# A change to a kernel

A Trainium2 kernel in raw Bass. Each change is traced through the code before it is run; then its result is given, and at the end why.

## The inputs

From the reference program:

~~~python
kernel_name = 'mk_decoder_postln_d1_seqx_r2_85cf12'
~~~

The reference program's inputs, by name, type and shape:

~~~text
x: float32 [8, 512, 512]
ctx_1024: float32 [8, 512, 512]
L0_attn_w_attn: float32 [1024, 512]
L0_attn_b_attn: float32 [1024]
L0_attn_w_k2: float32 [512, 512]
L0_attn_b_k2: float32 [512]
L0_attn_w_proj: float32 [512, 512]
L0_attn_b_proj: float32 [512]
L0_xattn_Wv: float32 [32, 32]
L0_xattn_Wk: float32 [32, 32]
L0_xattn_Wq: float32 [32, 32]
L0_xattn_Wo: float32 [512, 512]
L0_xattn_bo: float32 [512]
L0_ffn_gate_w: float32 [512, 8]
L0_ffn_w0: float32 [512, 512]
L0_ffn_b0: float32 [512]
L0_ffn_w1: float32 [512, 512]
L0_ffn_b1: float32 [512]
~~~

## The kernel

This version passes the check below. Parts that the changes do not touch are left out, as marked.

~~~python
from contextlib import ExitStack
import numpy as np
import concourse.bass as bass
from concourse import mybir
F32 = mybir.dt.float32
F32R = mybir.dt.float32r
BF16 = mybir.dt.bfloat16
ALU = mybir.AluOpType
ACT = mybir.ActivationFunctionType
AX = mybir.AxisListType.X
BATCH, SEQ, DIM, HEADS, EXPERTS = 8, 512, 512, 16, 8
P = 128
HEAD_DIM = DIM // HEADS
TILES = SEQ // P
# ... lines 15 to 26 stand in the diff
class Program:
    ENGINES = ("tensor", "vector", "scalar", "gpsimd", "sync")
    def __init__(self, nc, ctx):
        self.nc, self.ctx = nc, ctx
        self.queue = {e: [] for e in self.ENGINES}
        self.waited = {e: {} for e in self.ENGINES}
    def flag(self, name):
        return Flag(self.ctx.enter_context(self.nc.semaphore(name)))
    def put(self, engine, build, waits=(), flag=None, by=1):
        seen, need = self.waited[engine], {}
        for w in waits:
            if w is not None and seen.get(w[0], 0) < w[1]:
                need[w[0]] = max(need.get(w[0], 0), w[1])
        seen.update(need)
        self.queue[engine].append((list(need.items()), build, flag, by))
        if flag is None:
            return None
        flag.count += by
        return (flag, flag.count)
    def emit(self, engine, eng):
        for need, build, flag, by in self.queue[engine]:
# ... lines 48 to 50 left out
            if flag is not None:
                ins.then_inc(flag.sem, by)
# ... lines 53 to 55 left out
        prog = Program(nc, sems)
# ... lines 57 to 69 left out
class Shared:
    def __init__(self, nc, ctx, prog):
        def sb(name, shape, dt=F32):
            return ctx.enter_context(nc.sbuf_tensor(name, shape, dt))
        self.bank = [ctx.enter_context(nc.psum_tensor(f"bank{i}", [P, 512], F32)) for i in range(8)]
        self.bank_read = [None] * 8
        self.ident = sb("ident", [P, P])
        self.identb = sb("identb", [P, P], BF16)
        self.future = sb("future", [P, P], BF16)
        self.ones = sb("ones", [P, HEAD_DIM])
        self.prog, self.pool_last = prog, None
        self.wall = []
# ... lines 82 to 87 left out
        const = self.pool["const"]
# ... lines 89 to 96 left out
        self.const = on_pool(self, lambda e: e.affine_select(
            out=self.future[:, :], in_=self.future[:, :], compare_op=ALU.is_ge, fill=NEG, base=0,
            pattern=[[-1, P]], channel_multiplier=1), [], const)
# ... lines 100 to 107 left out
def chain(*gens):
    for gen in gens:
        yield from gen
def run(gen):
    for _ in gen:
        pass
def on_pool(sh, build, waits, flag):
    sh.pool_last = sh.prog.put("gpsimd", build, waits=[*waits, sh.pool_last], flag=flag)
    return sh.pool_last
def split(prog, engine_hi, hi, lo, x, waits, flag, act_flag=None):
    if engine_hi == "scalar":
        got = prog.put("scalar", lambda e: e.activation(hi, x, ACT.Copy), waits=waits, flag=act_flag)
    else:
        got = prog.put("vector", lambda e: e.tensor_copy(hi, x), waits=waits, flag=flag)
    return prog.put("vector", lambda e: e.tensor_tensor(lo, x, hi.bitcast(F32), ALU.subtract),
                    waits=[*waits, got], flag=flag)
class Banks:
    def __init__(self, *numbers):
        self.idle = list(numbers)
    def turn(self):
        self.idle.append(self.idle.pop(0))
        return self.idle[-1]
# ... lines 130 to 133 left out
class Stacks:
    def __init__(self, nc, ctx, prog, name, operands, ring):
        self.prog, self.ring = prog, ring
# ... lines 137 to 139 left out
        self.ready = {}
        self.read = [None] * ring
    def load(self, group, stage, staged):
        slot = group % self.ring
        dst, flag = self.tile[slot], self.landed[slot]
        h = HEAD_DIM
        for j in range(PER):
            rows = slice(h * j, h * j + h)
            for band, first, step in ((0, 0, 2), (1, 1, 1), (2, 0, 3)):
                src = stage[rows, first:first + step + 1:step, :]
                out = dst[h * band:h * band + h, :, j, :].bitcast(F32)
                got = self.prog.put("sync", lambda e, src=src, out=out: e.dma_start(out, src),
                                    waits=[staged, self.read[slot]], flag=flag, by=16)
        self.ready[group] = got
        return got
def softmax_attention(sh, prog, stacks, group, kt, causal, scale, ptile, p_free, p_ready):
    slot = group % stacks.ring
    first = kt * P if causal else 0
    q0 = min(first, SEQ - 256)
    for j in range(PER):
        b = 2 + sh.st_next
        sh.st_next ^= 1
        bank = sh.bank[b]
        kq = stacks.tile[slot]
        done = prog.put("tensor", lambda e, bank=bank, j=j: e.matmul(
            bank[:, 0:SEQ - q0], kq[0:98, 1, j, kt * P:kt * P + P], kq[0:98, 0, j, q0:SEQ],
            start=True, stop=True),
            waits=[stacks.ready[group], sh.shift_ready[group], sh.bank_read[b]], flag=sh.pe["scores_t"])
        if kt == TILES - 1 and j == PER - 1:
            stacks.read[slot] = done
        got = prog.put("scalar", lambda e, bank=bank, j=j: e.activation(
            ptile[:, j, 0:SEQ - first], bank[:, first - q0:SEQ - q0], ACT.Exp, scale=scale),
            waits=[done, p_free], flag=sh.act["exp"])
        sh.bank_read[b] = got
        if j < PER - 1:
            yield (SEQ - q0) / 2.4
    if causal:
        got = on_pool(sh, lambda e: e.affine_select(
            out=ptile[:, :, 0:P], in_=ptile[:, :, 0:P], compare_op=ALU.is_ge, fill=0.0, base=0,
            pattern=[[0, PER], [1, P]], channel_multiplier=-1), [got], sh.pool["mask"])
    p_ready[(group, kt)] = got
    yield (SEQ - q0) / 2.4
def weighted_sum(sh, prog, ptile, ready, v, v_ready, kt, causal, out_bank, flag):
    first = kt * P if causal else 0
    for j in range(PER):
        rows = slice(HEAD_DIM * j, HEAD_DIM * j + HEAD_DIM)
        got = prog.put("tensor", lambda e, j=j, rows=rows: e.matmul(
            sh.bank[out_bank][rows, first:SEQ], v(j), ptile[:, j, 0:SEQ - first],
            start=(kt == 0), stop=(kt == TILES - 1), skip_group_check=True),
            waits=[ready, v_ready, sh.bank_read[out_bank] if kt == 0 else None], flag=flag)
    return got
def head_max(sh, prog, stacks, group, j, causal):
    slot, m = group % stacks.ring, sh.negmax[group % 2]
    kq = stacks.tile[slot]
    for qt in range(TILES):
        b = sh.sm_next
        sh.sm_next ^= 1
        bank = sh.bank[b]
        keys = P * (qt + 1) if causal else SEQ
        done = prog.put("tensor", lambda e, bank=bank, qt=qt, keys=keys: e.matmul(
            bank[:, 0:max(keys, 256)], kq[0:96, 0, j, qt * P:qt * P + P], kq[0:96, 1, j, 0:max(keys, 256)],
            start=True, stop=not causal, skip_group_check=True),
            waits=[stacks.ready[group], sh.bank_read[b]], flag=sh.pe["scores"])
        if causal:
            done = prog.put("tensor", lambda e, bank=bank, qt=qt: e.matmul(
                bank[:, qt * P:qt * P + P], sh.identb[:, :], sh.future[:, :],
                start=False, stop=True, skip_group_check=True),
                waits=[sh.const], flag=sh.pe["scores"])
        col = j * TILES + qt
        got = prog.put("vector", lambda e, bank=bank, keys=keys, col=col: e.reduce_max(
            m[:, col:col + 1], bank[:, 0:keys], AX, negate=True),
            waits=[done, sh.negmax_read[group % 2]], flag=sh.dve["max"])
        sh.bank_read[b] = got
        yield max(keys, 256) / 2.4 + (60 if causal else 0)
    sh.maxed[group] = got
def shift_rows(sh, prog, stacks, group, maxed, bank):
    m, hl, slot = sh.negmax[group % 2], sh.shift[group % 2], group % stacks.ring
    n = PER * TILES
    done = prog.put("tensor", lambda e: e.transpose(sh.bank[bank][0:n, 0:P], m[:, :], sh.ident[:, :]),
                    waits=[maxed, sh.const, sh.bank_read[bank]], flag=sh.pe["small_t"])
# ... lines 220 to 222 left out
    hi = prog.put("scalar", lambda e: e.activation(hl[:, 0, :].bitcast(F32R), x, ACT.Copy),
                  waits=[done, free], flag=sh.act["misc"])
    lo = prog.put("vector", lambda e: e.tensor_tensor(hl[:, 1, :].bitcast(F32R), x, hl[:, 0, :], ALU.subtract),
                  waits=[hi, free], flag=sh.dve["misc"])
    sh.bank_read[bank] = lo
    for part in range(2):
        row = stacks.tile[slot][96 + part:97 + part, 0, :, :].rearrange("p j (t q) -> p (j t) q", q=P)
        got = prog.put("sync", lambda e, row=row, part=part: e.dma_start(row.bitcast(F32), hl[:, part, :]),
# ... lines 231 to 241 stand in the diff
                      sh.wall, sh.pool["const"])
    return got
class LayerNorm:
    def __init__(self, nc, ctx, sh, prog, name):
        sb = lambda n, s: ctx.enter_context(nc.sbuf_tensor(f"{name}_{n}", s, F32))
        self.sh, self.prog = sh, prog
# ... lines 248 to 251 left out
    def statistics(self, k, r, ready):
        put, flag = self.prog.put, self.sh.dve["ln"]
        g = put("vector", lambda e: e.bn_stats(self.stats[:, k, :], r), waits=[ready, self.applied, *self.sh.wall],
                flag=flag)
        self.last = put("vector", lambda e: e.bn_aggr(self.mv[:, k, :], self.stats[:, k, :]), waits=[g], flag=flag)
    def scales(self):
        put, flag = self.prog.put, self.sh.dve["ln"]
        g = put("vector", lambda e: e.tensor_scalar(self.rstd[:, :], self.mv[:, :, 1], EPS, None, ALU.add),
                waits=[self.last], flag=flag)
        g = on_pool(self.sh, lambda e: e.tensor_tensor(self.rstd[:, :], self.rstd[:, :], self.power[:, :], ALU.pow),
                    [g], self.sh.pool["mask"])
        self.ready = put("vector", lambda e: e.scalar_tensor_tensor(
            out=self.shift[:, :], in0=self.mv[:, :, 0], scalar=-1.0, in1=self.rstd[:, :],
            op0=ALU.mult, op1=ALU.mult), waits=[g], flag=flag)
    def apply(self, k, out, r, waits=()):
        self.applied = self.prog.put("scalar", lambda e: e.activation(
            out, r, ACT.Identity, bias=self.shift[:, k:k + 1], scale=self.rstd[:, k:k + 1]),
            waits=[self.ready, *waits], flag=self.sh.act["ln"])
        return self.applied
def matmul3(prog, out, pairs, waits, flag, start=True, stop=True):
    passes = [(a[x], b[y]) for a, b in pairs for x, y in ((0, 0), (1, 0), (0, 1))]
    for i, (a, b) in enumerate(passes):
        got = prog.put("tensor", lambda e, a=a, b=b, i=i: e.matmul(
            out, a, b, start=start and i == 0, stop=stop and i == len(passes) - 1),
            waits=waits, flag=flag if i == len(passes) - 1 else None)
# ... lines 277 to 279 left out
def load_split_weights(prog, sh, raw, raw_flags, jobs):
    free, got = [None] * len(raw), {}
    for i, (key, hi, lo, src) in enumerate(jobs):
# ... lines 283 to 285 left out
        landed = prog.put("sync", lambda e, tile=tile, src=src: e.dma_start(tile, src),
                          waits=[free[r], *sh.wall], flag=raw_flags[r], by=16)
        got[key] = split(prog, "vector", hi, lo, tile, [landed, *sh.wall], sh.dve["split"])
        free[r] = got[key]
    return got, free
def self_softmax_phase(nc, ctx, prog, sh, t):
    sb = lambda name, shape, dt=F32: ctx.enter_context(nc.sbuf_tensor(name, shape, dt))
    put = prog.put
# ... lines 294 to 296 left out
    xt_lo = [sb(f"xt_lo{i}", [P, GROUPS, SEQ], F32R) for i in range(2)]
    raw = [sb(f"raw{i}", [P, SEQ]) for i in range(2)]
    raw_landed = [prog.flag(f"raw_landed{i}") for i in range(2)]
# ... lines 300 to 309 stand in the diff
    bias_landed = prog.flag("bqk_landed")
    ones_ready = open_softmax(nc, ctx, prog, sh, stacks, "self")
    Y, L, dense = 4, 5, Banks(6, 7)
    bias_ready = put("sync", lambda e: e.dma_start(bias[:, :], t["b_attn"]), flag=bias_landed, by=16)
# ... lines 314 to 318 left out
    def load_xt(b, c):
        r = c % 2
        landed = put("sync", lambda e: e.dma_start(raw[r][:, :], t["x_t"][b, c * P:c * P + P, :]),
                     waits=[raw_free[r]], flag=raw_landed[r], by=16)
# ... lines 323 to 326 left out
    def project(g, which):
        b, h = divmod(g, GROUPS)
        bank, st = dense.hold(), stage[g % 2]
# ... lines 330 to 332 left out
        done = yield from matmul3(prog, sh.bank[bank][:, :], pairs, [w_all, xt_ready[b], sh.bank_read[bank]], sh.pe["dense"])
# ... lines 334 to 339 left out
        sh.bank_read[bank] = x
        dense.release(bank)
        if which == 0:
            out = qa[g % 2]
            got = put("vector", lambda e: e.scalar_tensor_tensor(
                out=out[:, :], in0=lo, scalar=LEAK, in1=lo, op0=ALU.mult, op1=ALU.min),
                waits=[x, qa_free[g % 2]], flag=sh.dve["misc"])
            qa_free[g % 2] = put("sync", lambda e: e.dma_start(t["qa"][b, h * P:h * P + P, :], out[:, :]),
                                 waits=[got], flag=qa_stored[g % 2], by=16)
# ... lines 349 to 352 left out
        yield 3 * SEQ / 2.4
    stage_free = [None, None]
    v_ready, v_free = {}, [None, None]
    def load_v(g):
        b, h = divmod(g, GROUPS)
# ... lines 358 to 398 stand in the diff
            shift_rows(sh, prog, stacks, g, sh.maxed[g], dense.turn())
            yield 53
    for c in range(GROUPS):
        load_xt(0, c)
    put("tensor", lambda e: e.nop(), waits=[ones_ready])
    for g in range(2):
        run(project(g, 0))
        run(project(g, 1))
# ... lines 407 to 416 stand in the diff
                load_xt(nb, (g % GROUPS) * 2 + kt - 2)
            if kt == 1 and 1 <= g and g + 1 < NG:
# ... lines 419 to 430 stand in the diff
def self_memory_phase(nc, ctx, prog, sh, t):
    sb = lambda name, shape, dt=F32: ctx.enter_context(nc.sbuf_tensor(name, shape, dt))
    put = prog.put
# ... lines 434 to 436 left out
    xt_hi = [sb(f"mxt_hi{i}", [P, GROUPS, SEQ], F32R) for i in range(2)]
    xt_lo = [sb(f"mxt_lo{i}", [P, GROUPS, SEQ], F32R) for i in range(2)]
    raw = [sb(f"mraw{i}", [P, SEQ]) for i in range(2)]
# ... lines 440 to 446 stand in the diff
    y = [sb(f"y{i}", [P, GROUPS, SEQ]) for i in range(2)]
    xr = sb("mxr", [P, TILES, DIM])
    xr_ready = [None]
    ln = LayerNorm(nc, ctx, sh, prog, "ln1")
# ... lines 451 to 455 left out
    Y2, dense = 4, Banks(5, 6, 7)
    wall = sh.wall
    put("sync", lambda e: e.dma_start(b2[:, :], t["b_k2"]), waits=wall, flag=small, by=16)
# ... lines 459 to 462 left out
    b2_ready = put("vector", lambda e: e.tensor_scalar(b2c[:, :], b2[:, :], kscale, None, ALU.mult),
                   waits=[small_ready], flag=sh.dve["misc"])
# ... lines 465 to 470 left out
    def load_xt(b, c):
        r = c % 2
        landed = put("sync", lambda e: e.dma_start(raw[r][:, :], t["x_t"][b, c * P:c * P + P, :]),
                     waits=[raw_free[r]], flag=raw_landed[r], by=16)
# ... lines 475 to 480 left out
        bank = dense.hold()
        pairs = [((w_hi[:, c, h * P:h * P + P], w_lo[:, c, h * P:h * P + P]),
                  (xt_hi[b % 2][:, c, :], xt_lo[b % 2][:, c, :])) for c in range(GROUPS)]
        done = yield from matmul3(prog, sh.bank[bank][:, :], pairs, [w_all, xt_ready[b], sh.bank_read[bank]], sh.pe["dense"])
# ... lines 485 to 492 left out
        sh.bank_read[bank] = th
# ... lines 494 to 502 left out
    y_ready, y_free, xs_ready, xs_free = {}, [None] * 3, {}, [None] * 2
    def load_y(g):
        b, h = divmod(g, GROUPS)
        ry = g % 3
        y_ready[g] = put("sync", lambda e: e.dma_start(y_ar[ry][:, :], t["y_ar"][b, h * P:h * P + P, :]),
                         waits=[y_free[ry], *wall], flag=y_landed[ry], by=16)
        r = g % 2
        cols = slice(h * P, h * P + P)
        body = t["x"][b, 1:1 + (TILES - 1) * P, cols].rearrange("(k p) d -> p k d", p=P)
        put("sync", lambda e: e.dma_start(xs[r][:, 0:TILES - 1, :], body),
            waits=[xs_free[r], xs_zero], flag=xs_landed[r], by=16)
        rest = t["x"][b, 1 + (TILES - 1) * P:SEQ, cols]
        xs_ready[g] = put("sync", lambda e: e.dma_start(xs[r][0:P - 1, TILES - 1, :], rest),
                          waits=[xs_free[r]], flag=xs_landed[r], by=16)
    e_ready, e_free = {}, [None] * 2
    def values(g):
        bank = dense.turn()
        for k in range(TILES):
            done = put("tensor", lambda e, k=k: e.transpose(
                sh.bank[bank][:, k * P:k * P + P], y_ar[g % 3][:, k * P:k * P + P], sh.ident[:, :]),
                waits=[y_ready[g], sh.bank_read[bank]], flag=sh.pe["small_t"])
        e_ready[g] = put("vector", lambda e: e.tensor_tensor(
            ev[g % 2][:, :, :].rearrange("p k d -> p (k d)"), xs[g % 2][:, :, :].rearrange("p k d -> p (k d)"),
            sh.bank[bank][:, :], ALU.subtract),
# ... lines 527 to 536 stand in the diff
            b = st_next[0]
            st_next[0] = (b + 1) % 4
            done = put("tensor", lambda e, b=b, j=j: e.matmul(
                sh.bank[b][:, 0:SEQ - q0], kq[0:96, 1, j, first:first + P], kq[0:96, 0, j, q0:SEQ],
                start=True, stop=True),
                waits=[stacks.ready[g], sh.bank_read[b]], flag=sh.pe["scores_t"])
            got = put("scalar", lambda e, b=b, j=j: e.activation(
                mt[u][:, j, 0:SEQ - first], sh.bank[b][:, first - q0:SEQ - q0], ACT.Copy, scale=0.5 * SCALE_SELF),
                waits=[done, m_free[u], *wall], flag=sh.act["exp"])
# ... lines 546 to 548 left out
        if kt == TILES - 1:
            stacks.read[slot] = done
        m_ready[(g, kt)] = on_pool(sh, lambda e: e.affine_select(
            out=mt[u][:, :, 0:P], in_=mt[u][:, :, 0:P], compare_op=ALU.is_ge, fill=0.0, base=-1,
            pattern=[[0, PER], [1, P]], channel_multiplier=-1), [got], sh.pool["mask"])
        yield (SEQ - q0) / 2.4
# ... lines 555 to 561 stand in the diff
        m_free[u] = got
        yield PER * (SEQ - kt * P) / 2.4
        if kt < TILES - 1:
            return
        e_free[g % 2] = got
        n = put("vector", lambda e: e.tensor_tensor(y[b % 2][:, h, :], sh.bank[Y2][:, :], y_ar[g % 3][:, :], ALU.add),
                waits=[got, y_ready[g], ysum_free[b % 2], *wall], flag=sh.dve["norm"])
        sh.bank_read[Y2] = y_free[g % 3] = ysum_ready[b] = n
    xr_free = [None]
    def project_out(b, k):
        bank = dense.hold()
        x = xr[:, k, :]
        if k == 0:
            xr_ready[0] = put("sync", lambda e: e.dma_start(
                xr[:, :, :], t["x"][b].rearrange("(k p) d -> p k d", p=P)),
                waits=[xr_free[0], *wall], flag=xr_landed, by=16)
        for c in range(GROUPS):
            done = put("tensor", lambda e, c=c: e.matmul(
                sh.bank[bank][:, :], y[b % 2][:, c, k * P:k * P + P], wp[:, c, :],
                start=(c == 0), stop=(c == GROUPS - 1)),
                waits=[ysum_ready[b], small_ready, sh.bank_read[bank]], flag=sh.pe["dense"])
            if c < GROUPS - 1:
                yield 4 * SEQ / 2.4
        if k == TILES - 1:
            ysum_free[b % 2] = done
        got = put("vector", lambda e: e.scalar_tensor_tensor(
            out=x, in0=bproj[:, :], scalar=2.0, in1=x, op0=ALU.mult, op1=ALU.add),
            waits=[xr_ready[0], small_ready], flag=sh.dve["misc"])
        got = put("vector", lambda e: e.tensor_tensor(x, sh.bank[bank][:, :], x, ALU.add),
                  waits=[done, got], flag=sh.dve["misc"])
        sh.bank_read[bank] = got
        dense.release(bank)
        ln.statistics(k, x, got)
        yield 4 * SEQ / 2.4
        if k < TILES - 1:
            return
        ln.scales()
        for i in range(TILES):
            got = ln.apply(i, xr[:, i, :], xr[:, i, :])
            yield 1
        xr_free[0] = put("sync", lambda e: e.dma_start(t["x1"][b].rearrange("(k p) d -> p k d", p=P), xr[:, :, :]),
                         waits=[got], flag=x1_stored, by=16)
    for c in range(GROUPS):
        load_xt(0, c)
# ... lines 606 to 612 stand in the diff
            if kt == 0 and g + 1 < NG:
                load_y(g + 1)
            if b + 1 < BATCH and kt >= 2 and h < 2:
# ... lines 616 to 628 stand in the diff
                                      *stacks.landed, *raw_landed, *y_landed, *xs_landed, xr_landed, x1_stored,
                                      qa_landed, small) if f.count]
def cross_phase(nc, ctx, prog, sh, t):
    sb = lambda name, shape, dt=F32: ctx.enter_context(nc.sbuf_tensor(name, shape, dt))
    put = prog.put
    wall = sh.wall
    wo = sb("wo", [P, GROUPS, DIM])
# ... lines 636 to 641 left out
    bo = sb("bo", [P, DIM])
    be = sb("bias_exp", [P, 2, DIM])
    raw = [sb(f"craw{i}", [P, SEQ]) for i in range(2)]
# ... lines 645 to 656 stand in the diff
    x2 = sb("x2", [P, TILES, DIM])
    x2t_hi, x2t_lo = sb("x2t_hi", [P, GROUPS, SEQ], F32R), sb("x2t_lo", [P, GROUPS, SEQ], F32R)
# ... lines 659 to 670 left out
    Y, L, dense = 4, 5, Banks(6, 7)
    zero = on_pool(sh, lambda e: e.memset(fold[:, :, :], 0.0), wall, sh.pool["const"])
    for i, name in enumerate(("wq", "wk", "wv")):
        for j in range(PER):
            d = slice(HEAD_DIM * j, HEAD_DIM * j + HEAD_DIM)
            put("sync", lambda e, i=i, d=d, name=name: e.dma_start(fold[d, i, d], t[name]),
                waits=[zero, *wall], flag=small, by=16)
# ... lines 678 to 682 left out
    bank = dense.turn()
    done = put("tensor", lambda e, bank=bank: e.matmul(sh.bank[bank][:, 0:P], fold[:, 0, :], fold[:, 1, :],
                                                       start=True, stop=True),
               waits=[small_ready, *wall], flag=sh.pe["dense"])
    a_ready = split(prog, "vector", a_hi[:, :], a_lo[:, :], sh.bank[bank][:, 0:P], [done, *wall], sh.dve["split"])
    sh.bank_read[bank] = a_ready
    raw_free = [None, None]
    for c in range(GROUPS):
        bank, r = dense.turn(), c % 2
        landed = put("sync", lambda e, r=r, c=c: e.dma_start(raw[r][:, :], t["wo_t"][c * P:c * P + P, :]),
                     waits=[raw_free[r], *wall], flag=raw_landed[r], by=16)
        done = put("tensor", lambda e, bank=bank, r=r: e.matmul(sh.bank[bank][:, :], fold[:, 2, :], raw[r][:, :],
                                                                start=True, stop=True),
                   waits=[small_ready, landed, sh.bank_read[bank]], flag=sh.pe["dense"])
# ... lines 697 to 699 left out
        sh.bank_read[bank] = wo_ready
# ... lines 701 to 715 left out
    v_ready, v_free = {}, [None, None]
# ... lines 717 to 722 left out
    def load_values(g):
        b, h = divmod(g, GROUPS)
        src = t["ctx"][b].rearrange("(k p) d -> p k d", p=P)[:, :, h * P:h * P + P]
        v_ready[g] = put("sync", lambda e: e.dma_start(v[g % 2][:, :, :], src), waits=[v_free[g % 2], *wall],
                         flag=v_landed[g % 2], by=16)
    def queries(g):
        b, h = divmod(g, GROUPS)
        bank = dense.turn()
        for k in range(TILES):
            done = put("tensor", lambda e, k=k: e.transpose(
                sh.bank[bank][:, k * P:k * P + P], x1[b % 2][:, k, h * P:h * P + P], sh.ident[:, :]),
                waits=[x1_ready[b], sh.bank_read[bank]], flag=sh.pe["small_t"])
        x1_used[b] = done
        got = put("scalar", lambda e: e.activation(x1t[:, 0, :], sh.bank[bank][:, :], ACT.Copy),
                  waits=[done, x1t_free[0], *wall], flag=sh.act["evac"])
        got = put("vector", lambda e: e.tensor_tensor(x1t[:, 1, :], sh.bank[bank][:, :],
                                                      x1t[:, 0, :].bitcast(F32), ALU.subtract),
                  waits=[got, x1t_free[0]], flag=sh.dve["split"])
        sh.bank_read[bank] = got
        yield TILES * 53
        bank2 = dense.turn()
        done = yield from matmul3(prog, sh.bank[bank2][:, :], [((a_hi[:, :], a_lo[:, :]), (x1t[:, 0, :], x1t[:, 1, :]))],
                       [a_ready, got, sh.bank_read[bank2]], sh.pe["dense"])
        x1t_free[0] = done
        q_hi, q_lo = stage[:, 0, :], stage[:, 1, :]
        hi = put("scalar", lambda e: e.activation(q_hi.bitcast(F32R), sh.bank[bank2][:, :], ACT.Copy),
                 waits=[done, stage_free[0]], flag=sh.act["evac"])
        staged = put("vector", lambda e: e.tensor_tensor(q_lo.bitcast(F32R), sh.bank[bank2][:, :], q_hi, ALU.subtract),
                     waits=[hi, stage_free[0]], flag=sh.dve["split"])
# ... lines 752 to 806 stand in the diff
            shift_rows(sh, prog, stacks, g, sh.maxed[g], dense.turn())
            yield 53
    x2_ready, x2_free, x2t_ready, x2t_free = {}, [None], {}, [None]
    def project_out(b, k):
        bank = dense.hold()
        x = x1[b % 2][:, k, :]
        biased = on_pool(sh, lambda e: e.tensor_tensor(x, x, bo[:, :], ALU.add), [small_ready, x1_used[b]],
# ... lines 814 to 826 stand in the diff
        dense.release(bank)
        ln2.statistics(k, x, got)
        yield 4 * SEQ / 2.4
        if k < TILES - 1:
            return
        ln2.scales()
        for i in range(TILES):
            got = ln2.apply(i, x2[:, i, :], x1[b % 2][:, i, :], [x2_free[0]])
            yield 1
        x2_ready[b] = x1_free[b % 2] = got
    def transpose_x2(b, c):
        bank = dense.turn()
        for k in range(TILES):
            done = put("tensor", lambda e, k=k: e.transpose(
                sh.bank[bank][:, k * P:k * P + P], x2[:, k, c * P:c * P + P], sh.ident[:, :]),
                waits=[x2_ready[b], sh.bank_read[bank]], flag=sh.pe["small_t"])
        hi = put("scalar", lambda e: e.activation(x2t_hi[:, c, :], sh.bank[bank][:, :], ACT.Copy),
                 waits=[done, x2t_free[0], *wall], flag=sh.act["evac"])
        x2t_ready[b] = put("vector", lambda e: e.tensor_tensor(
            x2t_lo[:, c, :], sh.bank[bank][:, :], x2t_hi[:, c, :].bitcast(F32), ALU.subtract),
            waits=[hi, x2t_free[0]], flag=sh.dve["split"])
        sh.bank_read[bank] = x2t_ready[b]
        yield TILES * 53
    gates_ready = {}
    gate_last, gate_used = [None], [None]
    def gates(b):
        bank = dense.hold()
        pairs = [((gate_hi[:, c, :], gate_lo[:, c, :]), (x2t_hi[:, c, :], x2t_lo[:, c, :])) for c in range(GROUPS)]
        done = yield from matmul3(prog, sh.bank[bank][0:EXPERTS, :], pairs, [gate_ready, x2t_ready[b], sh.bank_read[bank]],
                       sh.pe["dense"])
        got = put("scalar", lambda e: e.activation(lt[:, :], sh.bank[bank][0:EXPERTS, :], ACT.Copy),
                  waits=[done, gate_last[0], *wall], flag=sh.act["evac"])
        sh.bank_read[bank] = got
        dense.release(bank)
        bank2 = dense.turn()
# ... lines 862 to 869 left out
        sh.bank_read[bank2] = g
        col = lambda n: gs[n][:, :]
        wide = lambda ap, n=EXPERTS: ap.unsqueeze(2).to_broadcast([P, TILES, n])
# ... lines 873 to 890 left out
    def expert(b, k, i):
        bank = dense.hold()
        pairs = [((x2t_hi[:, c, k * P:k * P + P], x2t_lo[:, c, k * P:k * P + P]),
                  (e_hi[:, i, c, :], e_lo[:, i, c, :])) for c in range(GROUPS)]
        done = yield from matmul3(prog, sh.bank[bank][:, :], pairs, [exp_ready, x2t_ready[b], sh.bank_read[bank]], sh.pe["dense"])
        if k == TILES - 1 and i == 1:
            x2t_free[0] = done
        z, r = zt[:, :], i
        g = put("vector", lambda e: e.tensor_tensor(z, sh.bank[bank][:, :], be[:, i, :], ALU.add),
                waits=[done, small_ready, z_free[0]], flag=sh.dve["ffn"])
        sh.bank_read[bank] = g
        dense.release(bank)
        a = put("scalar", lambda e: e.activation(tanh[r][:, :], z, ACT.Tanh, scale=0.5), waits=[g, tanh_free[r]],
                flag=sh.act["evac"])
        g = put("vector", lambda e: e.scalar_tensor_tensor(out=tanh[r][:, :], in0=tanh[r][:, :], scalar=1.0, in1=z,
                                                           op0=ALU.add, op1=ALU.mult), waits=[a], flag=sh.dve["ffn"])
        z_free[0] = g
        w = gs[f"w{i}"][:, k:k + 1]
        g = put("scalar", lambda e: e.activation(tanh[r][:, :], tanh[r][:, :], ACT.Copy, scale=w),
                waits=[g, gates_ready[b]], flag=sh.act["evac"])
        gate_used[0] = g
        tanh_free[r] = g = on_pool(sh, lambda e: e.tensor_tensor(x2[:, k, :], x2[:, k, :], tanh[r][:, :], ALU.add),
                                   [g, x2t_ready[b]], sh.pool["mask"])
        yield 3 * SEQ / 2.4
        if i == 1:
            ln3.statistics(k, x2[:, k, :], g)
        if i == 1 and k == TILES - 1:
            ln3.scales()
            for n in range(TILES):
                got = ln3.apply(n, x2[:, n, :], x2[:, n, :])
                yield 1
            x2_free[0] = put("sync", lambda e: e.dma_start(t["out"][b].rearrange("(k p) d -> p k d", p=P), x2[:, :, :]),
# ... lines 923 to 936 stand in the diff
    for g in range(2):
        load_values(g)
        keys(g)
# ... lines 940 to 973 stand in the diff
           L0_attn_b_proj, L0_xattn_Wv, L0_xattn_Wk, L0_xattn_Wq, L0_xattn_Wo, L0_xattn_bo,
           L0_ffn_gate_w, L0_ffn_w0, L0_ffn_b0, L0_ffn_w1, L0_ffn_b1):
    import concourse.bacc as bacc
    from concourse.bass_utils import run_bass_kernel_spmd
# ... lines 978 to 1002 left out
~~~

## The check

Each version is built for the chip and then run in the instruction-level simulator with its race detector on. The run must end, and the outputs must be finite and agree with the reference within bounds. A version can fail by a data race, a semaphore race, a deadlock, NaN or inf, wrong values, a read of memory that it has not written, or a refusal by the build. The simulator fills memory that was never written with NaN and refuses most reads of bytes that still belong to an earlier tile. The race detector takes semaphore waits and drains, with what follows from them, as order. Queue order serves between TensorE's matmuls and transposes, except in the row-tile case below; on another engine it does not order a compute instruction's write after an earlier compute instruction's read, whatever the distance. It also counts as data races, when nothing orders them, two engines on one PSUM bank and 32-partition quadrant, reads included; two matmuls from different row tiles of one tiling mode into one bank and quadrant; and two Pool instructions in which different Q7 cores both read or both write the same 16 partitions, the cores being counted from each operand's start partition. A wait on an engine's compute instruction covers its earlier compute instructions. Most reads of SBUF or PSUM bytes last written under another tensor's name are refused, padding included.

## Change 1, to the kernel above

~~~diff
--- before.py
+++ after.py
@@ -15,12 +15,14 @@
 GROUPS = DIM // P
 PER = P // HEAD_DIM
 NG = BATCH * GROUPS
+STEPS = GROUPS * TILES
 SCALE_SELF = float(HEAD_DIM) ** -0.5
 SCALE_CROSS = float(DIM) ** -0.5
 LEAK = 0.02
 EPS = 1e-5
 NEG = -1.0e30
 LEAD = 5
+LAG = 2
 class Flag:
     def __init__(self, sem):
         self.sem, self.count = sem, 0
@@ -231,11 +233,45 @@
                        waits=[hi, lo, stacks.read[slot]], flag=stacks.landed[slot], by=16)
     sh.shift_free[group % 2] = got
     sh.shift_ready[group] = got
+def load_row_sums(sh, prog, norm, rows, sums, ready):
+    raw, total = norm["raw"], norm["total"]
+    got = [prog.put("scalar", lambda e, tile=tile, bank=bank: e.activation(tile[:, :], sh.bank[bank][:, :], ACT.Copy),
+                    waits=[w, norm["last"]], flag=sh.act["misc"])
+           for tile, bank, w in ((raw, rows, ready[0]), (total, sums, ready[1]))]
+    sh.bank_read[rows], sh.bank_read[sums] = got
+    return got
+def normalise(sh, prog, norm, dense, out, ready, out_free):
+    raw, total, inverse = norm["raw"], norm["total"], norm["inverse"]
+    def transposed(bank, wait):
+        for k in range(TILES):
+            done = prog.put("tensor", lambda e, k=k: e.transpose(
+                sh.bank[bank][:, k * P:k * P + P], total[:, k * P:k * P + P], sh.ident[:, :]),
+                waits=[wait, sh.bank_read[bank]], flag=sh.pe["small_t"])
+        return done
+    bank = dense.turn()
+    done = transposed(bank, ready[1])
+    inv = prog.put("vector", lambda e: e.reciprocal(
+        inverse[:, :], sh.bank[bank][:, :].rearrange("p (a r) -> p a r", r=HEAD_DIM)[:, :, 0]),
+        waits=[done, norm["last"]], flag=sh.dve["norm"])
+    sh.bank_read[bank] = inv
+    wide = prog.put("vector", lambda e: e.tensor_copy(
+        total[:, :].rearrange("p (a r) -> p a r", r=HEAD_DIM),
+        inverse[:, :].unsqueeze(2).to_broadcast([P, TILES * PER, HEAD_DIM])), waits=[inv, done], flag=sh.dve["norm"])
+    yield TILES * 53
+    bank2 = dense.turn()
+    done = transposed(bank2, wide)
+    norm["last"] = sh.bank_read[bank2] = prog.put("vector", lambda e: e.tensor_tensor(
+        out, sh.bank[bank2][:, :], raw[:, :], ALU.mult),
+        waits=[done, ready[0], out_free], flag=sh.dve["norm"])
+    yield TILES * 53
 def open_softmax(nc, ctx, prog, sh, stacks, name):
     sh.negmax = [ctx.enter_context(nc.sbuf_tensor(f"{name}_negmax{i}", [P, PER * TILES], F32)) for i in range(2)]
     sh.shift = [ctx.enter_context(nc.sbuf_tensor(f"{name}_shift{i}", [PER * TILES, 2, P], F32)) for i in range(2)]
     sh.negmax_read, sh.shift_free, sh.shift_ready = [None] * 2, [None] * 2, {}
     sh.sm_next = sh.st_next = 0
+    sb = lambda n, shape: ctx.enter_context(nc.sbuf_tensor(f"{name}_{n}", shape, F32))
+    sh.norm = {"raw": sb("y_raw", [P, SEQ]), "total": sb("row_sum", [P, SEQ]),
+               "inverse": sb("inverse", [P, TILES * PER]), "last": None}
     sh.maxed = {}
     for r in range(stacks.ring):
         got = on_pool(sh, lambda e, r=r: e.memset(stacks.tile[r][96:128, 1, :, :].bitcast(F32), 1.0),
@@ -300,10 +336,9 @@
     stage = [sb(f"stage{i}", [P, 4, SEQ]) for i in range(2)]
     qa = [sb(f"qa_out{i}", [P, SEQ]) for i in range(2)]
     stacks = Stacks(nc, ctx, prog, "qk", 2, 3)
-    pt = [sb(f"pt{i}", [P, PER, SEQ]) for i in range(2)]
+    pt = [sb(f"pt{i}", [P, PER, SEQ]) for i in range(LAG + 1)]
     v = [sb(f"v{i}", [P, TILES, P]) for i in range(2)]
     v_landed = [prog.flag(f"v_landed{i}") for i in range(2)]
-    recip, y_raw = sb("recip", [P, SEQ]), sb("y_raw", [P, SEQ])
     y_ar = [sb(f"y_ar{i}", [P, SEQ]) for i in range(2)]
     y_stored = [prog.flag(f"y_stored{i}") for i in range(2)]
     qa_stored = [prog.flag(f"qa_stored{i}") for i in range(2)]
@@ -358,41 +393,27 @@
         src = t["x"][b].rearrange("(k p) d -> p k d", p=P)[:, :, h * P:h * P + P]
         v_ready[g] = put("sync", lambda e: e.dma_start(v[g % 2][:, :, :], src), waits=[v_free[g % 2]],
                          flag=v_landed[g % 2], by=16)
-    p_free, p_ready = [None, None], {}
+    p_free, p_ready = [None] * (LAG + 1), {}
     y_free = [None, None]
-    norm_last = [None]
+    summed = {}
     def sums(g, kt):
-        u = (g * TILES + kt) % 2
-        cost = PER * (SEQ - kt * P) / 2.4
-        got = weighted_sum(sh, prog, pt[u], p_ready[(g, kt)],
-                           lambda j: v[g % 2][:, kt, HEAD_DIM * j:HEAD_DIM * j + HEAD_DIM],
-                           v_ready[g], kt, True, Y, sh.pe["pv"])
+        u = (g * TILES + kt) % (LAG + 1)
+        cost = 4 * (SEQ - kt * P) / 2.4
+        rows = weighted_sum(sh, prog, pt[u], p_ready[(g, kt)],
+                            lambda j: v[g % 2][:, kt, HEAD_DIM * j:HEAD_DIM * j + HEAD_DIM],
+                            v_ready[g], kt, True, Y, sh.pe["pv"])
+        yield cost
+        p_free[u] = total = weighted_sum(sh, prog, pt[u], p_ready[(g, kt)], lambda j: sh.ones[:, :], sh.const, kt,
+                                         True, L, sh.pe["pv"])
         if kt == TILES - 1:
-            v_free[g % 2] = got
-            raw_ready = put("scalar", lambda e: e.activation(y_raw[:, :], sh.bank[Y][:, :], ACT.Copy),
-                            waits=[got, norm_last[0]], flag=sh.act["misc"])
-            sh.bank_read[Y] = raw_ready
+            v_free[g % 2] = rows
+            summed[g] = load_row_sums(sh, prog, sh.norm, Y, L, (rows, total))
         yield cost
-        got = weighted_sum(sh, prog, pt[u], p_ready[(g, kt)], lambda j: sh.ones[:, :], sh.const, kt, True, L,
-                           sh.pe["pv"])
-        p_free[u] = got
-        yield cost
-        if kt < TILES - 1:
-            return
-        b, h = divmod(g, GROUPS)
-        got = put("scalar", lambda e: e.activation(recip[:, :], sh.bank[L][:, :], ACT.Copy),
-                  waits=[got, norm_last[0]], flag=sh.act["misc"])
-        sh.bank_read[L] = got
-        for q in range(TILES):
-            cols = slice(q * P, q * P + P)
-            r = put("vector", lambda e, cols=cols: e.reciprocal(recip[:, cols], recip[:, cols]), waits=[got],
-                    flag=sh.dve["norm"])
-            yield 1
-        n = put("vector", lambda e: e.tensor_tensor(y_ar[g % 2][:, :], y_raw[:, :], recip[:, :], ALU.mult),
-                waits=[r, raw_ready, y_free[g % 2]], flag=sh.dve["norm"])
-        norm_last[0] = n
+    def outputs(g):
+        b, h = divmod(g, GROUPS)
+        yield from normalise(sh, prog, sh.norm, dense, y_ar[g % 2][:, :], summed[g], y_free[g % 2])
         y_free[g % 2] = put("sync", lambda e: e.dma_start(t["y_ar"][b, h * P:h * P + P, :], y_ar[g % 2][:, :]),
-                            waits=[n], flag=y_stored[g % 2], by=16)
+                            waits=[sh.norm["last"]], flag=y_stored[g % 2], by=16)
     def maxima(g, j):
         yield from head_max(sh, prog, stacks, g, j, True)
         if j == PER - 1:
@@ -407,10 +428,10 @@
         load_v(g)
     for n in range(LEAD):
         run(maxima(*divmod(n, PER)))
-    last = None
+    pending = []
     for g in range(NG):
         for kt in range(TILES):
-            u = (g * TILES + kt) % 2
+            u = (g * TILES + kt) % (LAG + 1)
             ahead = g * TILES + kt + LEAD
             nb = g // GROUPS + 1
             if nb < BATCH and kt >= 2 and g % GROUPS < 2:
@@ -419,12 +440,15 @@
                 load_v(g + 1)
             weave(
                 (softmax_attention(sh, prog, stacks, g, kt, True, SCALE_SELF, pt[u], p_free[u], p_ready), 700),
-                (sums(*last) if last else None, 1800),
+                (sums(*pending.pop(0)) if len(pending) == LAG else None, 1800),
+                (outputs(g - 1) if kt == 2 and g > 0 else None, 450),
                 (maxima(*divmod(ahead, PER)) if ahead < NG * PER else None, 900),
                 (project(g + 2, kt) if kt < 2 and g + 2 < NG else None, 2560),
             )
-            last = (g, kt)
-    run(sums(*last))
+            pending.append((g, kt))
+    for job in pending:
+        run(sums(*job))
+    run(outputs(NG - 1))
     tail = [f for f in (y_free + qa_free)]
     sh.wall = [(f, f.count) for f in (*sh.pe.values(), *sh.dve.values(), *sh.act.values(), *sh.pool.values(),
                                       *stacks.landed, *raw_landed, *v_landed) if f.count] + tail
@@ -440,7 +464,7 @@
     raw_landed = [prog.flag(f"mraw_landed{i}") for i in range(2)]
     stage = sb("mstage", [P, 4, SEQ])
     stacks = Stacks(nc, ctx, prog, "ma", 2, 2)
-    mt = [sb(f"mt{i}", [P, PER, SEQ]) for i in range(2)]
+    mt = [sb(f"mt{i}", [P, PER, SEQ]) for i in range(LAG + 1)]
     y_ar = [sb(f"my_ar{i}", [P, SEQ]) for i in range(3)]
     xs = [sb(f"x_next{i}", [P, TILES, P]) for i in range(2)]
     ev = [sb(f"e{i}", [P, TILES, P]) for i in range(2)]
@@ -527,10 +551,10 @@
             waits=[done, xs_ready[g], e_free[g % 2], *wall], flag=sh.dve["misc"])
         sh.bank_read[bank] = xs_free[g % 2] = e_ready[g]
         yield TILES * 53
-    m_ready, m_free = {}, [None] * 2
+    m_ready, m_free = {}, [None] * (LAG + 1)
     st_next = [0]
     def memory_scores(g, kt):
-        u, slot, first = (g * TILES + kt) % 2, g % stacks.ring, kt * P
+        u, slot, first = (g * TILES + kt) % (LAG + 1), g % stacks.ring, kt * P
         q0 = min(first, SEQ - 256)
         kq = stacks.tile[slot]
         for j in range(PER):
@@ -555,7 +579,7 @@
     ysum_ready, ysum_free = {}, [None] * 2
     def memory_sums(g, kt):
         b, h = divmod(g, GROUPS)
-        u = (g * TILES + kt) % 2
+        u = (g * TILES + kt) % (LAG + 1)
         got = weighted_sum(sh, prog, mt[u], m_ready[(g, kt)],
                            lambda j: ev[g % 2][:, kt, HEAD_DIM * j:HEAD_DIM * j + HEAD_DIM],
                            e_ready[g], kt, True, Y2, sh.pe["pv"])
@@ -606,7 +630,7 @@
     load_y(0)
     run(project(0))
     run(values(0))
-    last = None
+    pending = []
     for g in range(NG):
         b, h = divmod(g, GROUPS)
         for kt in range(TILES):
@@ -616,13 +640,14 @@
                 load_xt(b + 1, 2 * h + kt - 2)
             weave(
                 (memory_scores(g, kt), 700),
-                (memory_sums(*last) if last else None, 900),
+                (memory_sums(*pending.pop(0)) if len(pending) == LAG else None, 900),
                 (project(g + 1) if kt == 0 and g + 1 < NG else None, 2560),
                 (values(g + 1) if kt == 2 and g + 1 < NG else None, 200),
-                (project_out(b - 1, h) if kt in (1,) and b > 0 else None, 3400),
+                (project_out(b - 1, h) if kt == 3 and b > 0 else None, 3400),
             )
-            last = (g, kt)
-    run(memory_sums(*last))
+            pending.append((g, kt))
+    for job in pending:
+        run(memory_sums(*job))
     for k in range(TILES):
         run(project_out(BATCH - 1, k))
     sh.wall = [(f, f.count) for f in (*sh.pe.values(), *sh.dve.values(), *sh.act.values(), *sh.pool.values(),
@@ -645,12 +670,10 @@
     raw_landed = [prog.flag(f"craw_landed{i}") for i in range(2)]
     stacks = Stacks(nc, ctx, prog, "cqk", 2, 3)
     stage = sb("cstage", [P, 4, SEQ])
-    pt = [sb(f"cpt{i}", [P, PER, SEQ]) for i in range(2)]
+    pt = [sb(f"cpt{i}", [P, PER, SEQ]) for i in range(LAG + 1)]
     v = [sb(f"cv{i}", [P, TILES, P]) for i in range(2)]
     v_landed = [prog.flag(f"cv_landed{i}") for i in range(2)]
-    rowsum, y_raw = sb("crowsum", [P, SEQ]), sb("cy_raw", [P, SEQ])
-    recip = sb("crecip", [P, TILES * PER])
-    y = [sb(f"cy{i}", [P, GROUPS, SEQ]) for i in range(2)]
+    y = sb("cy", [P, GROUPS, SEQ])
     x1 = [sb(f"cx1_{i}", [P, TILES, DIM]) for i in range(2)]
     x1_landed = [prog.flag(f"cx1_landed{i}") for i in range(2)]
     x1t = sb("x1t", [P, 2, SEQ], F32R)
@@ -752,55 +775,24 @@
         sh.bank_read[bank2] = staged
         stage_free[0] = stacks.load(g, stage, staged)
         yield 3 * SEQ / 2.4
-    p_free, p_ready = [None, None], {}
-    y_ready, y_free, norm_last = {}, [None, None], [None]
+    p_free, p_ready = [None] * (LAG + 1), {}
+    y_ready, y_free, summed = {}, [None], {}
     def sums(g, kt):
-        u = (g * TILES + kt) % 2
-        got = weighted_sum(sh, prog, pt[u], p_ready[(g, kt)],
-                           lambda j: v[g % 2][:, kt, HEAD_DIM * j:HEAD_DIM * j + HEAD_DIM],
-                           v_ready[g], kt, False, Y, sh.pe["pv"])
+        u = (g * TILES + kt) % (LAG + 1)
+        rows = weighted_sum(sh, prog, pt[u], p_ready[(g, kt)],
+                            lambda j: v[g % 2][:, kt, HEAD_DIM * j:HEAD_DIM * j + HEAD_DIM],
+                            v_ready[g], kt, False, Y, sh.pe["pv"])
+        yield 4 * SEQ / 2.4
+        p_free[u] = total = weighted_sum(sh, prog, pt[u], p_ready[(g, kt)], lambda j: sh.ones[:, :], sh.const, kt,
+                                         False, L, sh.pe["pv"])
         if kt == TILES - 1:
-            v_free[g % 2] = got
-            raw_ready = put("scalar", lambda e: e.activation(y_raw[:, :], sh.bank[Y][:, :], ACT.Copy),
-                            waits=[got, norm_last[0]], flag=sh.act["misc"])
-            sh.bank_read[Y] = raw_ready
-        yield PER * SEQ / 2.4
-        got = weighted_sum(sh, prog, pt[u], p_ready[(g, kt)], lambda j: sh.ones[:, :], sh.const, kt, False, L,
-                           sh.pe["pv"])
-        p_free[u] = got
-        if kt == TILES - 1:
-            norm_jobs.append((g, raw_ready, put(
-                "scalar", lambda e: e.activation(rowsum[:, :], sh.bank[L][:, :], ACT.Copy),
-                waits=[got, norm_last[0]], flag=sh.act["misc"])))
-            sh.bank_read[L] = norm_jobs[-1][2]
-        yield PER * SEQ / 2.4
-    norm_jobs = []
-    def normalise():
-        g, raw_ready, sum_ready = norm_jobs.pop()
-        b, h = divmod(g, GROUPS)
-        bank = dense.turn()
-        for k in range(TILES):
-            done = put("tensor", lambda e, k=k: e.transpose(
-                sh.bank[bank][:, k * P:k * P + P], rowsum[:, k * P:k * P + P], sh.ident[:, :]),
-                waits=[sum_ready, sh.bank_read[bank]], flag=sh.pe["small_t"])
-        inv = put("vector", lambda e: e.reciprocal(
-            recip[:, :], sh.bank[bank][:, :].rearrange("p (a r) -> p a r", r=HEAD_DIM)[:, :, 0]),
-            waits=[done, norm_last[0]], flag=sh.dve["norm"])
-        sh.bank_read[bank] = inv
-        wide = put("vector", lambda e: e.tensor_copy(
-            rowsum[:, :].rearrange("p (a r) -> p a r", r=HEAD_DIM),
-            recip[:, :].unsqueeze(2).to_broadcast([P, TILES * PER, HEAD_DIM])), waits=[inv, done], flag=sh.dve["norm"])
-        yield TILES * 53
-        bank2 = dense.turn()
-        for k in range(TILES):
-            done = put("tensor", lambda e, k=k: e.transpose(
-                sh.bank[bank2][:, k * P:k * P + P], rowsum[:, k * P:k * P + P], sh.ident[:, :]),
-                waits=[wide, sh.bank_read[bank2]], flag=sh.pe["small_t"])
-        y_ready[b] = put("vector", lambda e: e.tensor_tensor(
-            y[b % 2][:, h, :], sh.bank[bank2][:, :], y_raw[:, :], ALU.mult),
-            waits=[done, raw_ready, y_free[b % 2]], flag=sh.dve["norm"])
-        norm_last[0] = sh.bank_read[bank2] = y_ready[b]
-        yield TILES * 53
+            v_free[g % 2] = rows
+            summed[g] = load_row_sums(sh, prog, sh.norm, Y, L, (rows, total))
+        yield 4 * SEQ / 2.4
+    def outputs(g):
+        b, h = divmod(g, GROUPS)
+        yield from normalise(sh, prog, sh.norm, dense, y[:, h, :], summed[g], y_free[0])
+        y_ready[b] = sh.norm["last"]
     def maxima(g, j):
         yield from head_max(sh, prog, stacks, g, j, False)
         if j == PER - 1:
@@ -814,13 +806,13 @@
                          sh.pool["mask"])
         for c in range(GROUPS):
             done = put("tensor", lambda e, c=c: e.matmul(
-                sh.bank[bank][:, :], y[b % 2][:, c, k * P:k * P + P], wo[:, c, :],
+                sh.bank[bank][:, :], y[:, c, k * P:k * P + P], wo[:, c, :],
                 start=(c == 0), stop=(c == GROUPS - 1)),
                 waits=[y_ready[b], wo_ready, sh.bank_read[bank]], flag=sh.pe["dense"])
             if c < GROUPS - 1:
                 yield 4 * SEQ / 2.4
         if k == TILES - 1:
-            y_free[b % 2] = done
+            y_free[0] = done
         got = put("vector", lambda e: e.tensor_tensor(x, sh.bank[bank][:, :], x, ALU.add),
                   waits=[done, biased], flag=sh.dve["misc"])
         sh.bank_read[bank] = got
@@ -923,14 +915,14 @@
                              waits=[got], flag=out_stored, by=16)
     zt = sb("z", [P, DIM])
     def after(b, step):
-        if 1 <= step <= 4:
-            return project_out(b, step - 1), 3400
-        if step in (5, 6):
-            return chain(transpose_x2(b, 2 * step - 10), transpose_x2(b, 2 * step - 9)), 420
-        if step == 7:
+        if 3 <= step <= 6:
+            return project_out(b, step - 3), 3400
+        if step == 8:
+            return chain(*(transpose_x2(b, c) for c in range(GROUPS))), 840
+        if step == 9:
             return gates(b), 2560
-        if step >= 8:
-            return expert(b, (step - 8) // 2, step % 2), 2560
+        if 10 <= step < 10 + 2 * TILES:
+            return expert(b, (step - 10) // 2, step % 2), 2560
         return None, 0
     load_x1(0)
     put("tensor", lambda e: e.nop(), waits=[ones_ready])
@@ -940,34 +932,44 @@
         run(queries(g))
     for n in range(LEAD):
         run(maxima(*divmod(n, PER)))
-    last = None
+    pending = []
     for g in range(NG):
         b, h = divmod(g, GROUPS)
         for kt in range(TILES):
             step, ahead = h * TILES + kt, g * TILES + kt + LEAD
-            u = (g * TILES + kt) % 2
+            u = (g * TILES + kt) % (LAG + 1)
             if b == 0 and h < 2:
                 exp_ready = load_expert(h, kt)
             if kt == 1 and g >= 1 and g + 1 < NG:
                 load_values(g + 1)
             if kt == 1 and g + 2 < NG:
                 keys(g + 2)
-            if step == 5 and b + 1 < BATCH:
+            if step == 7 and b + 1 < BATCH:
                 load_x1(b + 1)
+            work, cost = after(b - 1, step)
+            if b == 0:
+                work, cost = None, 0
+            if kt == 2 and g > 0:
+                work, cost = chain(*([work] if work else []), outputs(g - 1)), cost + 450
+            older = after(b - 2, step + STEPS) if b > 1 else (None, 0)
             weave(
                 (softmax_attention(sh, prog, stacks, g, kt, False, SCALE_CROSS, pt[u],
-                                   p_free[u] if g or kt > 1 else wall[0], p_ready), 860),
-                (sums(*last) if last else None, 1900),
-                (normalise() if kt == 1 and g > 0 else None, 450),
+                                   p_free[u] if g * TILES + kt > LAG else wall[0], p_ready), 860),
+                (sums(*pending.pop(0)) if len(pending) == LAG else None, 1900),
                 (maxima(*divmod(ahead, PER)) if ahead < NG * PER else None, 900),
                 (queries(g + 2) if kt == 1 and g + 2 < NG else None, 900),
-                after(b - 1, step) if b > 0 else (None, 0),
+                (work, cost),
+                older,
             )
-            last = (g, kt)
-    run(sums(*last))
-    run(normalise())
-    for step in range(1, 16):
-        run(after(BATCH - 1, step)[0])
+            pending.append((g, kt))
+    for job in pending:
+        run(sums(*job))
+    run(outputs(NG - 1))
+    for b in (BATCH - 2, BATCH - 1):
+        for step in range(STEPS if b < BATCH - 1 else 0, 2 * STEPS):
+            work, _ = after(b, step)
+            if work:
+                run(work)
     sh.stores = [(out_stored, out_stored.count)]
 SCRATCH = ("y_ar", "qa", "x1")
 def kernel(x, ctx_1024, L0_attn_w_attn, L0_attn_b_attn, L0_attn_w_k2, L0_attn_b_k2, L0_attn_w_proj,
~~~

### Trace

**1. Inventory, hunk by hunk.**
- Constants: `STEPS` = 16 and `LAG` = 2.
- New `load_row_sums` and `normalise`: banks Y and L are copied to `raw` and `total`, two dense banks are used for transposes, and `inverse` is [P, 16].
- `open_softmax`: allocates `sh.norm`, with `last` = None in each phase.
- Self phase buffers: `pt` goes from 2 to 3 tiles; `recip` and `y_raw` are dropped.
- Self `sums`: slot modulus is 3, row sums go through `summed`; new `outputs(g)`.
- Self loop: `pending` list, sums two steps late, `outputs(g - 1)` at kt 2.
- Memory phase: `mt` goes to 3 tiles, `pending` list, `project_out` moves from kt 1 to kt 3.
- Cross phase: `pt` goes to 3, `y` becomes one tile, `sums`/`outputs` as above, `after` steps renumbered, `load_x1` at step 7, `older` added, new tail loops.

**2. Operands of `normalise`.** The transposes read `total` (SBUF, F32) against `sh.ident` into a full [P, P] block of a dense bank, and the same shape was used before. `reciprocal` reads one PSUM tensor; the last multiply reads one PSUM input and one SBUF input (`raw`), so the one-PSUM-input rule in the Trainium skill's PSUM page is kept. `total` is written in full by the ScalarE copy, then by `tensor_copy` waiting on `done` of the four transposes. `inverse` is written by `reciprocal` before it is read. The two-input ops start at partition 0 on both sides. All legal.

**3. Does `raw` or `total` get overwritten early?** `load_row_sums` for g waits on `norm["last"]`. In the self phase `summed[g]` is formed in iteration (g+1, 1), and `outputs(g)` runs at (g+1, 2), setting `last`. The next `load_row_sums` comes at (g+2, 1), after that. The wait carries the fresh value. Closed by `waits=[w, norm["last"]]`.

**4. `pt` ring by hand.** Let n = 4g + kt. Iteration n writes `pt[n % 3]`. Sums of n−2 run in iteration n. Slot n % 3 was last used by n−3, whose sums ran in iteration n−1, so `p_free[u]` passed as an argument is already the value from n−3. Iteration 3: slot 0, sums(0,0) ran at iteration 2, set. Closed by `p_free[u] = total`. For memory, `m_free[u]` follows the same arithmetic. For cross, `g * TILES + kt > LAG` is false for n = 0, 1, 2, where `wall[0]` is passed, and from n = 3 `p_free[0]` is set.

**5. When does sums(g−1, 3) now run?** At the start of iteration (g, 0), `pending` is [(g−1,2), (g−1,3)], so (g−1,2) is popped. At (g, 1) it is [(g−1,3), (g,0)], so sums(g−1,3) is popped there, inside `weave`. Formerly `last` gave sums(g−1,3) at (g, 0). Everything that reads a result of sums(·,3) has to be checked against this one-step shift, among it the readers of `v_free`, `summed`, `e_free`, `y_free` and `ysum_ready`.

**6. `v` reload in the self phase.** The unchanged loop has `if kt == 1 and 1 <= g and g + 1 < NG:` followed by `load_v(g + 1)`, before the `weave` call of that same iteration. `load_v` uses `waits=[v_free[g % 2]]` with g+1 for g, and the list is evaluated at the call.
Trip g = 1, kt = 1: `load_v(2)` writes `v[0]`. `v_free = [None, None]` at that point, because `v_free[0] = rows` is executed by sums(0,3), and step 5 puts that in the following weave. So the DMA is queued with no wait.
Then the same iteration queues the TensorE matmuls of sums(0,3), which read `v[0][:, 3, 32j:32j+32]` and wait only on `p_ready[(0,3)]` and `v_ready[0]` (an earlier DMA).
Trip g = 2: `load_v(3)` into `v[1]` takes `v_free[1]`, again None, since sums(1,3) is popped in that weave. Middle trip g = 10: `load_v(11)` takes `v_free[1]` from sums(7,3), not sums(9,3). Last trip g = 30 behaves likewise.

**7. Can something else order it?** `put` only forms waits on counts that already exist. Every SyncE entry ahead of `load_v(2)` was queued before the matmuls of sums(0,3) were put, so none can wait on a count those matmuls raise; nor can anything that those entries depend on. In the other direction, TensorE would have to finish sums(0,3) before the DMA starts, and SyncE has no such wait. Nor does the matmul wait on `v_ready[2]`. So the read of `v[0]` and the DMA write of `v[0]` are unordered on every schedule.

**8. Is it a semaphore race first?** `v_landed[0]` goes to 16 by load 0 and 32 by load 2. TensorE consumes the wait at 16 in sums(0,0), iteration (0,2). The `qa` store of project(3,0) at (1,0) is on SyncE ahead of `load_v(2)` and depends on a later TensorE matmul. So the first load had fully landed before the second is issued. That suspicion goes away; the data conflict stays.

**9. Cross phase, same place.** `if kt == 1 and g >= 1 and g + 1 < NG:` calls `load_values(g + 1)` before the weave, with `v_free[g % 2]` and the wall. sums(g−1,3) is again queued later in that iteration. The same race repeats.

**10. Memory phase.** `load_y(g + 1)` at kt 0 uses ring 3, whose slot was freed by memory_sums(g−2,3) at (g−1,1): in time. `values(g + 1)` at kt 2 needs `e_free` from (g,1): in time. `project_out(b - 1, h)` at kt 3 follows `ysum_ready` of (g,1). These hold.

**11. Cross `y` and `x2`.** `outputs` for h = 0 of batch b runs at step 6 behind project_out(b−1,3) in one `chain`; `y_free[0]` is read lazily after `y_free[0] = done`. outputs of h = 3 lands at step 2 and project_out starts at step 3. `load_x1(b + 1)` at step 7 follows `x1_free` of step 6. Experts end at `older` steps 0 and 1, before x2 is rewritten at step 6. Clean. In the tail, `after` returns None from step 18 on.

**12. Space.** One more 8 KiB `pt` or `mt` tile per phase, partly offset; the full sum cannot be formed from the printed lines.

**13. Forecast.** The strongest finding is step 6: the value reload lost its dependence on the last weighted sum of the group using that slot, from g = 1 on. It is certain on every schedule and reached early in the first phase. Wrong values could follow if the DMA lands early, but the unordered access is expected to be reported first.

Verdict before the run: it fails with a data race (chance of passing: 4 in 100).

### Result

The version failed with a data race.

~~~text
RaceCondition: Single-core race (core 0)
WRITE(v0) without proper synchronization with prior op READ(v0) which is PE instruction #212, but this WRITE is only synchronized with PE instructions through #209. The current op is SDMA packets on HWDGE queue of SP (qSPDynamicHW) engines 0,1,2,3,4,5,6,7,8,9,10,11,12,13,14,15 (#61 on engine 0).
Prior Instruction I-338 :  PE Matmult wait:S[pool_mask]>=4 out=[dt.float32@bank4_set+384:[[512, 32], [1, 128]]] in=[dt.float32@pt0_set:[[2048, 128], [1, 128]], dt.float32@v0_set+384:[[512, 128], [1, 32]]] start_tensor_calc=False stop_tensor_calc=True tile_size=(128, 32) tile_position=(0, 0)  update:S[pe_pv]++1
Current Instruction I-24624 :  SP DMACopy out=[dt.float32@v0_set:[[512, 128], [128, 4], [1, 128]]] in=[dt.float32@in_x_set+256:[[512, 128], [65536, 4], [1, 128]]] queue=qSPDynamicHW mode=Copy oob_is_err=True cce_op=AluOpType.bypass single_packet=False ant_dge_precooked=True  update:S[v_landed0]+=16
~~~

## Trying a fix

Step 6 found it: WRITE(v0) is `load_v(2)` at g = 1, kt = 1. PE #212 reads `v0` at +384 and `pt0` in sums(0,3), beyond the synchronized #209. Step 9 names the same slip in `load_values`; both reloads must follow the weave that sets `v_free`.

~~~diff
--- before.py
+++ after.py
@@ -437,5 +437,5 @@
             if nb < BATCH and kt >= 2 and g % GROUPS < 2:
                 load_xt(nb, (g % GROUPS) * 2 + kt - 2)
-            if kt == 1 and 1 <= g and g + 1 < NG:
+            if kt == 2 and 1 <= g and g + 1 < NG:
                 load_v(g + 1)
             weave(
@@ -941,5 +941,5 @@
             if b == 0 and h < 2:
                 exp_ready = load_expert(h, kt)
-            if kt == 1 and g >= 1 and g + 1 < NG:
+            if kt == 2 and g >= 1 and g + 1 < NG:
                 load_values(g + 1)
             if kt == 1 and g + 2 < NG:
~~~

At (g, 2) `v_free[(g + 1) % 2]` already holds the last matmul of sums(g-1,3), so the DMA waits for it. The first reader, sums(g+1,0), is queued only at (g+1, 2), so `v_ready` exists in time. Each wait names an earlier entry, hence no deadlock, and no space is added. The remaining risk is a later fault that the first hid, chiefly in the cross phase, where `gates` and `queries` now share step 9 and two dense banks. Chance of passing: 84 in 100.

The patched version passed the check.

The run confirms that both moved reloads pass together; it tests neither hunk alone and was not on a chip. The patch cures the fault with a real wait. It gives up one step of the failing version's lead. The forecast says `v_free` holds "the last matmul of sums(g-1,3)"; it is `rows`, the last value matmul, and the `sh.ones` matmuls come after it. The printed code shows no further place to mend.

## Why change 1 failed

Before the change, `sums(*last)` queued sums(0,3) in iteration (1,0), so `v_free[0]` was set when (1,1) called `load_v(2)`; that call order alone protected the unchanged lines. The rule comes from `put` and the message: a wait covers only counts that exist when `put` runs. The Trainium skill's architecture page says engines synchronise only through semaphores and calls unsynchronised concurrent access a real hazard. A chip could therefore overwrite the values before the matmul reads them. Chip behaviour was not run.

The trace in hindsight. Steps 5 to 7 decided it, and the message confirms their pair. Step 9's cross-phase twin follows from the code, but the failing run stopped before showing it, and the passing run moved both loads at once. Step 4 accepted `wall[0]` for cross iterations 0, 1 and 2 without asking whether one wall entry is enough. The patched version keeps that single entry and passes, so the check found enough order there. Step 12's open space doubt is settled for the builder, since the failing version was built and run. Its "partly offset" is wrong phase by phase: in the cross phase the dropped second `cy` tile offsets the extra `cpt` tile in full, while in the self phase `y_raw` and `row_sum` only take the place of the dropped `recip` and `y_raw`, so the extra `pt` tile is not offset. Steps 10 and 11 fit the pass, since the patch leaves those schedules unchanged.

To carry over. When a software pipeline's consumer is delayed by a step, recheck each buffer reload that reads a "free" token while the program is being queued: the reload must be called after the delayed consumer of that buffer has stored its token, or be ordered after that consumer's last read in another way.
